# A change to a kernel

A Trainium2 kernel in raw Bass. Each change is traced through the code before it is run; then its result is given, and at the end why.

## The inputs

From the reference program:

~~~python
kernel_name = 'mk_gps_d1_gnn_r8_5c8d10'
~~~

The reference program's inputs, by name, type and shape:

~~~text
x: float32 [1250, 512]
src: int32 [40000]
dst: int32 [40000]
edge_weight1: float32 [40000, 1]
L0_gnn_eps: float32 [4]
L0_gnn_We: float32 [4, 1, 512]
L0_gnn_be: float32 [4, 512]
L0_gnn_W1: float32 [4, 512, 512]
L0_gnn_b1: float32 [4, 512]
L0_gnn_gamma: float32 [4, 512]
L0_gnn_beta: float32 [4, 512]
L0_gnn_W2: float32 [4, 512, 512]
L0_gnn_b2: float32 [4, 512]
L0_mix_Wq: float32 [512, 512]
L0_mix_bq: float32 [512]
L0_mix_Wk: float32 [512, 512]
L0_mix_bk: float32 [512]
L0_mix_Wv: float32 [512, 512]
L0_mix_bv: float32 [512]
L0_mix_Wp: float32 [512, 512]
L0_mix_bp: float32 [512]
L0_ffn_Ws: float32 [512, 8]
L0_ffn_bs: float32 [8]
L0_ffn_W1: float32 [8, 512, 256]
L0_ffn_b1: float32 [8, 256]
L0_ffn_W2: float32 [8, 256, 512]
L0_ffn_b2: float32 [8, 512]
~~~

## The kernel

This version passes the check below. Parts that the changes do not touch are left out, as marked.

~~~python
import concourse.bass as bass
from concourse import mybir
from contextlib import ExitStack
def build_gps_block(nc, io, out):
    f32, i32, b16 = mybir.dt.float32, mybir.dt.int32, mybir.dt.bfloat16
    ALU, ACT, AX = mybir.AluOpType, mybir.ActivationFunctionType, mybir.AxisListType
    P = 128
    N, D = io["x"].shape
    E = io["src"].shape[0]
    L = io["L0_gnn_W1"].shape[0]
    NE, _, F = io["L0_ffn_W1"].shape
    HD = D // 8
# ... lines 13 to 15 left out
    NT = -(-N // P)
# ... lines 17 to 37 left out
    MIXED = (1, 2, 3)
# ... lines 39 to 54 left out
    WIN = 32
    NW = -(-N // WIN)
    AW = N + WIN + 2
# ... lines 58 to 94 left out
    def step_tiles(l, j):
        if j == 0:
            return [(0, 0, chunks_of(l, 0).index(0))]
# ... lines 98 to 103 left out
    def done(l, j):
        return sum_order(l).index(j) + 1
    def l_sums(l, j):
        before = sum(len(parts_of(m, i)) for m in range(l) for i in range(NJ[m] - FINE))
# ... lines 108 to 181 left out
        at = KV0 + 5 * t // 2
# ... lines 183 to 192 left out
    for at, tiles in NORMS:
        pe_jobs[at] += [("norms", t) for t in tiles]
    dve_jobs[45].append(("norms", 0))
    for m, at in enumerate((3, 5, 7)):
# ... lines 197 to 217 left out
    def row_tile(l, t):
        return (t * SR, SR) if l < L - 1 else (t * P, rows(t))
    with ExitStack() as ctx:
        def sb(name, shape, dt=f32):
            return ctx.enter_context(nc.sbuf_tensor(name, shape, dt))
        def sem(name):
            return ctx.enter_context(nc.semaphore(name))
# ... lines 225 to 239 left out
        onehot = sb("onehot", [P, SLOTS, U, WIN])
        mix = sb("mix", [P, NT, D])
        aggT = sb("aggT", [P, KD, AW])
        xT = sb("xT", [P, KD, NT * P])
        rowbuf = xT[:, :, :].rearrange("p k n -> p (k n)").rearrange("p (t d) -> p t d", t=NT)
        aggflat = aggT[:, :, :].rearrange("p k n -> p (k n)")
# ... lines 246 to 251 left out
        pick_oh = [xT[:, 2 * b:2 * b + 2, 1024:1024 + SW // 2 * WIN] for b in range(2)]
# ... lines 253 to 263 left out
        at = NT * P // 2
# ... lines 265 to 270 left out
        at = (min(RING) - 1) * U * D
# ... lines 272 to 277 left out
        at = 2 * HALF
# ... lines 279 to 282 left out
        at = EXT
# ... lines 284 to 365 left out
        iota = sb("iota", [P, WIN])
# ... lines 367 to 376 left out
        eps1 = sb("eps1", [P, L])
# ... lines 378 to 386 left out
        group_sum = lg[:, :, :, :].rearrange("p a t e -> p (a t e)")[:, 0:KD * WIN].rearrange("p (a n) -> p a n", a=KD)
        NORM = KD * 2
        norms = lg[:, :, :, :].rearrange("p a t e -> p (a t e)")[:, KD * WIN:KD * WIN + NT * NORM].rearrange("p (t h) -> p t h", t=NT)
# ... lines 390 to 392 left out
        iota_i = parts[:, 0, P:P + WIN].bitcast(i32)
# ... lines 394 to 472 left out
        pick_relu = sem("pick_relu")
        pick_summed = sem("pick_summed")
        pick_out = sem("pick_out")
        pick_window = sem("pick_window")
        flushed = sem("flushed")
        slow_idx = sem("slow_idx")
        slow_got = sem("slow_got")
        slow_sum = sem("slow_sum")
        slow_relu = sem("slow_relu")
        slow_oh = sem("slow_oh")
        slow_win = sem("slow_win")
        slow_add = sem("slow_add")
        q_done = sem("q_done")
        k_done = sem("k_done")
        v_done = sem("v_done")
        mix_t = sem("mix_t")
        mix_exp = sem("mix_exp")
        q_ready = sem("q_ready")
        k_ready = sem("k_ready")
        v_ready = sem("v_ready")
        kv_done = sem("kv_done")
        kvblk_ready = sem("kvblk_ready")
        nd_done = sem("nd_done")
        att_ready = sem("att_ready")
        att_turned = sem("att_turned")
        att_columns = sem("att_columns")
        proj_done = sem("proj_done")
        mix_done = sem("mix_done")
        h_done = sem("h_done")
        h_stats = sem("h_stats")
        h_copied = sem("h_copied")
        slow_h = sem("slow_h")
        slow_hs = sem("slow_hs")
        slow_hc = sem("slow_hc")
        mm1_done = sem("mm1_done")
        shift_ready = sem("shift_ready")
        z_ready = sem("z_ready")
        mm2_done = sem("mm2_done")
        b2g_loaded = sem("b2g_loaded")
        biased = sem("biased")
# ... lines 513 to 518 stand in the diff
        logits_done = sem("logits_done")
        logits_copied = sem("logits_copied")
        logits_turned = sem("logits_turned")
        l_exp_in = sem("l_exp_in")
        l_exp = sem("l_exp")
        gate_ready = sem("gate_ready")
        consts_made = sem("consts_made")
        ffn_bias_loaded = sem("ffn_bias_loaded")
        rows_stored = sem("rows_stored")
        rank_done = sem("rank_done")
        places_ready = sem("places_ready")
        token_done = sem("token_done")
        token_ready = sem("token_ready")
        xg_got = [sem(f"xg_got{b}") for b in range(AHEAD)]
        xgT_done = sem("xgT_done")
        xgT_ready = sem("xgT_ready")
        hid_done = sem("hid_done")
        hid_sum = sem("hid_sum")
        hid_ready = sem("hid_ready")
        hidT_done = sem("hidT_done")
        hidT_ready = sem("hidT_ready")
        y_done = sem("y_done")
        y_out = sem("y_out")
        chances_ready = sem("chances_ready")
        chances_done = sem("chances_done")
        pads_out = sem("pads_out")
        block = ctx.enter_context(nc.Block())
        def rows_of(l, j):
            return short if j == 0 else slots[:, slot_of(l, j), :, :]
        def stored_by(t):
            return windows_stored[[t in g for g in STORED].index(True)]
        def by_tile(ap):
            return ap.rearrange("p (t n) -> p t n", n=P)
        def going_at(t):
            if t < SPARE:
                return going[t]
            return parts[:, t - SPARE, :] if t < SPARE + 2 else going[t - SPARE - 2]
        def split_before(l):
            return MIXED.index(l) * NT
# ... lines 558 to 564 left out
        turn_bank = (ps[4], ps[5], ps[7], ps[1])
        def take_bank(l, T):
            return ps[4 + T % TAKES]
# ... lines 568 to 577 left out
        def _(sp):
# ... lines 579 to 621 left out
            def edge_terms(l):
                sp.wait_ge(mm1_done, l * KD)
                sp.dma_start(we_bc[:, :], io["L0_gnn_We"].rearrange("l a d -> (l a) d")[bass.ds(l, 1), :].to_broadcast([P, D])).then_inc(we_loaded, 16)
                sp.dma_start(be_bc[:, :], io["L0_gnn_be"][bass.ds(l, 1), :].to_broadcast([P, D])).then_inc(be_loaded, 16)
# ... lines 626 to 630 left out
            def first_weights(l):
                sp.dma_start(w1[:, :, :], io["L0_gnn_W1"].rearrange("l (k p) n -> p (l k) n", p=P)[:, bass.ds(l * KD, KD), :]).then_inc(w1_loaded, 16)
            def store_table(l):
                for t in range(NT):
                    at, r = row_tile(l - 1, t)
                    sp.wait_ge(staged, (l - 1) * NT + t + 1)
# ... lines 637 to 645 left out
            def second_weights(l):
                sp.wait_ge(mm2_done, l * NT)
                sp.dma_start(b2g_bc, io["L0_gnn_b2"][bass.ds(l, 1), :].to_broadcast([P, D])).then_inc(b2g_loaded, 16)
                sp.dma_start(w2[:, :, :], io["L0_gnn_W2"].rearrange("l (k p) n -> p (l k) n", p=P)[:, bass.ds(l * KD, KD), :]).then_inc(w2_loaded, 16)
# ... lines 650 to 679 left out
            for t in range(NT):
                sp.wait_ge(staged, (L - 1) * NT + t + 1)
# ... lines 682 to 686 left out
        def _(gp):
# ... lines 688 to 693 left out
            gp.iota(iota_i[:, :], [[1, WIN]], base=0, channel_multiplier=0).then_inc(iota_made, 1)
# ... lines 695 to 697 left out
            def gather(to, done, idx):
                gp.indirect_dma_start(out=to, out_offset=None, in_=table[:, :],
                                      in_offset=bass.IndirectOffsetOnAxis(ap=idx, axis=0)).then_inc(done, 16)
# ... lines 701 to 749 left out
            for i in range(NS + BEHIND):
                if i < NS:
                    if i >= AHEAD:
                        gp.wait_ge(y_out, i - AHEAD + 1)
                    gp.indirect_dma_start(out=pairs[i % AHEAD], out_offset=None, in_=pair_table.rearrange("n a d -> n (a d)"),
                                          in_offset=bass.IndirectOffsetOnAxis(ap=token_i[:, i:i + 1], axis=0)).then_inc(xg_got[i % AHEAD], 16)
                if i >= BEHIND:
# ... lines 757 to 760 left out
                    gp.indirect_dma_start(out=out, out_offset=bass.IndirectOffsetOnAxis(ap=out_i[:, j:j + 1], axis=0), in_=yrow[j % len(yrow)],
                                          in_offset=None, bounds_check=N - 1, oob_is_err=False).then_inc(out_stored[j % len(yrow)], 16)
        @block.vector
        def _(v):
# ... lines 765 to 807 left out
            step(v.tensor_scalar(edge_rows[:, 0, :], edge_rows[:, 5, :], float(WIN), BIG, ALU.is_lt, ALU.mult))
# ... lines 809 to 822 left out
            v.memset(aggT[:, :, N:AW], 0.0)
            v.memset(xT[:, :, N:], 0.0)
            v.wait_ge(small_loaded, 128)
            step(v.tensor_scalar(eps1[:, :], eps_bc[:, :], 1.0, None, ALU.add))
            v.wait_ge(xnT_ready, NT)
            for k in range(KD):
                v.tensor_scalar(aggT[:, k, 0:N], xT[:, k, 0:N], eps1[:, 0:1], None, ALU.mult)
# ... lines 830 to 844 left out
            v.sem_inc(flushed)
            v.sem_inc(flushed)
            v.sem_inc(flushed)
            v.sem_inc(slow_add)
            v.sem_inc(prep_done)
            def one_hots(l, j):
# ... lines 851 to 858 left out
                if l in MIXED:
                    (c, u, _), w, uu = tiles[0], width_of(l), U // width_of(l)
                    step(v.tensor_tensor(onehot[:, k, :, :].rearrange("p (u c) n -> p u c n", c=w),
                                         iota[:, :].unsqueeze(1).unsqueeze(1).to_broadcast([P, uu, w, WIN]),
                                         relT[:, c:c + w, u:u + uu].rearrange("p c u -> p u c").unsqueeze(3).to_broadcast([P, uu, w, WIN]), ALU.is_equal))
                    return
                for u in sorted({u for _, u, _ in tiles}):
                    xs = [x for x, tile in enumerate(tiles) if tile[1] == u]
                    c, r = tiles[xs[0]][0], len(xs)
                    ins = v.tensor_tensor(onehot[:, k, xs[0]:xs[0] + r, :], iota[:, :].unsqueeze(1).to_broadcast([P, r, WIN]),
                                          relT[:, c:c + r, u].unsqueeze(2).to_broadcast([P, r, WIN]), ALU.is_equal)
# ... lines 870 to 888 left out
            def add_fine(l, j):
                f = fine_of(l, j)
                if f > 0:
                    one_hots(l, j)
                for p in range(PAIRS):
                    v.wait_ge(last_got[f][p], (l + 1) * PAIR * 16)
                    add_tiles(l, j, range(p * PAIR, (p + 1) * PAIR)).then_inc(last_summed, 1)
                    if p == 0:
                        flush_sets(l, j)
                    if p == 1:
                        flush_picked(l, j)
                if f == FINE - 1:
                    early_stats(l, sorted(EARLY_LAST.values()))
                    flush_set(l, NSET[l] - 1)
            def base_of(c):
                return v.value_load(base_i[0:1, c:c + 1], min_val=0, max_val=N - 1)
            def flush_set(l, s):
                bases = [base_of(c) for c in chunks_of(l, s)]
                v.wait_ge(window_done, SB[l] + s + 1)
                for i, c in enumerate(chunks_of(l, s)):
                    v.wait_ge(flushed, l * (NC + 1) + 3 + ORDER[l]["j", c])
                    at = aggT[:, :, bass.ds(bases[i], WIN)]
                    v.tensor_tensor(at, by_tile(ps[2])[:, :, i * WIN:(i + 1) * WIN], at, ALU.add).then_inc(flushed, 1)
            def flush_sets(l, j):
                for s in sets_at(l, j, FLUSH_BEHIND):
                    flush_set(l, s)
            def flush_pick(l, q):
                base = base_of(picked[q])
                v.wait_ge(pick_window, QB[l] + q + 1)
                v.wait_ge(flushed, l * (NC + 1) + 3 + ORDER[l]["q", q])
                at = aggT[:, :, bass.ds(base, WIN)]
                step(v.tensor_reduce(group_sum, pick_fold[:, :].rearrange("p (a g n) -> p a n g", a=KD, g=G), AX.X, ALU.add))
                v.tensor_tensor(at, group_sum, at, ALU.add).then_inc(flushed, 1)
            def flush_picked(l, j):
                if l in MIXED and fold_at(j - 1) is not None:
                    flush_pick(l, fold_at(j - 1))
            def early_stats(l, es):
                for e in es:
# ... lines 927 to 933 stand in the diff
                if QB[l] + q >= 2:
                    v.wait_ge(pick_summed, (QB[l] + q - 1) * SW)
                if q > 0:
                    picked_places(q)
                b = source_of(q)
                loads = MIXED.index(l) + 1 if q == 0 else MIXED.index(l) * (NQ // 2) + (q + 1) // 2
                v.wait_ge(pick_loaded[b], loads * 32)
                at = pick_src[b][0:SR, :]
                v.tensor_scalar(at, at, node_up[0:SR, :], None, ALU.is_equal).then_inc(pick_ready, 1)
            def messages(l):
                if l in MIXED:
                    v.wait_ge(terms_ready, l + 1)
                else:
                    v.wait_ge(we_loaded, 16)
                if l in MIXED:
# ... lines 949 to 954 stand in the diff
                    add_edges(l, AHEAD_STEPS)
                else:
                    add_edges(l, 0)
                    one_hots(l, 1)
                for j in range(1, NJ[l]):
                    whole = fine_of(l, j) is None
                    if whole:
                        if l not in MIXED or j > AHEAD_STEPS:
                            add_edges(l, j)
                        flush_sets(l, j)
                        flush_picked(l, j)
                        if l in MIXED and ready_at(j) is not None:
                            picked_ready(l, ready_at(j))
                        if l not in MIXED or j >= AHEAD_STEPS:
                            one_hots(l, j + 1)
                    else:
                        add_fine(l, j)
                    beside(l, j)
                    if whole:
                        early_stats(l, early_of(l, j - 1))
            def general(l):
                left = v.value_load(left_i[0:1, 0:1], min_val=0, max_val=1)
                with v.If(left > 0):
                    with v.Fori(0, NC) as c:
                        v.wait_ge(slow_got, (l * NC + c + 1) * U * 16)
                        for u in range(U):
                            ins = v.scalar_tensor_tensor(out=slots[:, 0, u, :], in0=we_bc[:, :], scalar=wT[:, bass.ds(c, 1), u:u + 1].rearrange("p a b -> p (a b)"),
                                                         in1=slots[:, 0, u, :], op0=ALU.mult, op1=ALU.add)
                        ins.then_inc(slow_sum, 1)
                        v.wait_ge(slow_add, (l * NC + c) * (2 * NW + 1) + 1)
                        v.tensor_copy(f_rem[:, :], remT[:, bass.ds(c, 1), :].rearrange("p a u -> p (a u)")).then_inc(slow_add, 1)
                        with v.Fori(0, NW) as w:
                            done = (l * NC + c) * (2 * NW + 1) + w * 2
                            v.wait_ge(slow_add, done + 2)
                            v.tensor_tensor(f_oh, iota[:, :].unsqueeze(1).to_broadcast([P, U, WIN]),
                                            f_rem[:, :].unsqueeze(2).to_broadcast([P, U, WIN]), ALU.is_equal).then_inc(slow_oh, 1)
                            v.wait_ge(slow_oh, (l * NC + c) * NW + w + 1)
                            v.tensor_scalar(f_rem[:, :], f_rem[:, :], float(WIN), None, ALU.subtract).then_inc(slow_add, 1)
                            v.wait_ge(slow_win, (l * NC + c) * NW + w + 1)
                            at = aggT[:, :, bass.ds(w * WIN, WIN)]
                            v.tensor_tensor(at, ps[0][:, 0:KD * WIN].rearrange("p (a b) -> p a b", a=KD), at, ALU.add).then_inc(slow_add, 1)
# ... lines 996 to 998 left out
            def batch_norm(l, base):
# ... lines 1000 to 1006 left out
                bstep(v.tensor_copy(cur[:, :, :], par[:, :, bass.ds(l * KD, KD)]))
# ... lines 1008 to 1031 left out
            def job(l, kind, i):
                if kind == "q":
# ... lines 1034 to 1036 left out
                    v.scalar_tensor_tensor(out=mix[:, tiles[0]:tiles[-1] + 1, f * P:(f + 1) * P], in0=by_tile(ps[3 + i % 3][:, 0:w]),
                                           scalar=bq_one[:, f:f + 1], in1=by_tile(att_exp[i % 2][:, 0:w]), op0=ALU.add, op1=ALU.max).then_inc(q_ready, 1)
# ... lines 1039 to 1093 left out
                if kind == "window" and i == 1:
                    v.tensor_scalar(by_chunk(edge_of[:, 1, QU:EU]), of_sorted(relT), float(WIN), None, ALU.is_lt)
                    v.tensor_scalar(by_chunk(edge_of[:, 1, 0:QU]), of_picked(relT), float(WIN), None, ALU.is_lt)
# ... lines 1097 to 1187 left out
                v.scalar_tensor_tensor(out=at, in0=by_chunk(edge_of[:, 5, 0:QU]), scalar=-BIG, in1=at, op0=ALU.mult, op1=ALU.add)
                for m, table_of in enumerate((idxT, remT, relT, wT)):
                    ins = v.tensor_copy(of_sorted(table_of), in_order[:, :, m, :])
                step(ins)
            def bias_row(l, t):
                r = row_tile(l, t)[1]
                v.wait_ge(mm2_done, l * NT + t + 1)
                at = (t * D + D - 1) // (NT * P)
                v.wait_ge(z_ready, l * NZ + (KD + 1 if t == 0 else 2 * KD + 1 + at))
                v.tensor_tensor(rowbuf[0:r, t, :], row_bank(t)[0:r, :], b2g_bc[0:r, :], ALU.add).then_inc(biased, 1)
            def stage_row(l, t):
                r = row_tile(l - 1, t)[1]
                v.wait_ge(biased, (l - 1) * NT + t + 1)
                if t >= SPARE + 2:
                    g = [t - SPARE - 2 in group for group in STORED].index(True)
                    v.wait_ge(windows_stored[g], (l + 1) * len(STORED[g]) * 16)
                v.scalar_tensor_tensor(out=going_at(t)[0:r, :], in0=rowbuf[0:r, t, :], scalar=0.0, in1=be_bc[0:r, :],
                                       op0=ALU.max, op1=ALU.add).then_inc(staged, 1)
            def leave_rest(l, t):
                r = row_tile(l - 1, t)[1]
                v.wait_ge(high_ready, split_before(l) + t + 1)
                if split_before(l) + t > 0:
                    v.wait_ge(pieces_ready, split_before(l) + t)
                v.tensor_tensor(rest[0:r, :], going_at(t)[0:r, :], pieces[0:r, t, 0, :], ALU.subtract).then_inc(rest_ready, 1)
            def last_piece(l, t):
                r = row_tile(l - 1, t)[1]
                v.wait_ge(mid_ready, split_before(l) + t + 1)
                v.tensor_tensor(pieces[0:r, t, 2, :], rest[0:r, :], pieces[0:r, t, 1, :], ALU.subtract).then_inc(pieces_ready, 1)
            def stage_rows(l):
                v.wait_ge(b2g_loaded, l * 16)
                for t in range(NT):
                    bias_row(l - 1, t)
                    if t == 0:
                        v.wait_ge(be_loaded, l * 16 + 16)
                    stage_row(l, t)
                    if t >= 2:
                        last_piece(l, t - 2)
                    if t >= 1:
# ... lines 1226 to 1244 stand in the diff
            n[0] += batch_norm(0, n[0])
            for l in MIXED:
                stage_rows(l)
                messages(l)
                general(l)
                if l == L - 1:
                    v.wait_ge(parts_done, JB[L])
                    step(v.memset(ws, 0.0))
                n[0] += batch_norm(l, n[0])
            v.wait_ge(b2g_loaded, L * 16)
            for t in range(NT):
                r = rows(t)
                bias_row(L - 1, t)
                v.wait_ge(biased, (L - 1) * NT + t + 1)
                v.scalar_tensor_tensor(out=mix[0:r, t, :], in0=rowbuf[0:r, t, :], scalar=0.0, in1=mix[0:r, t, :],
                                       op0=ALU.max, op1=ALU.add).then_inc(x2_ready, 1)
                v.wait_ge(x2_ready, t + 1)
                step(v.bn_stats(stats[0:r, t, :], mix[0:r, t, :]))
                step(v.bn_aggr(mv[0:r, t, :], stats[0:r, t, :]))
                for b, (t0, t1) in enumerate(NORMED):
                    if t == t1 - 1:
                        root_of_var(t0, t1, L + 2 + b)
                        if t1 < NT:
                            step(v.scalar_tensor_tensor(out=sc[:, 7, t0:t1], in0=mv[:, t0:t1, 0], scalar=-1.0, in1=sc[:, 3, t0:t1], op0=ALU.mult, op1=ALU.mult))
                            v.sem_inc(shift_ready)
            t0, t1 = NORMED[-1]
            v.wait_ge(staged, (L - 1) * NT + t0)
            for t in range(t0, t1):
                r = rows(t)
                v.tensor_scalar(ln_rows[t][0:r, :], mix[0:r, t, :], mv[0:r, t, 0:1], sc[0:r, 3, t:t + 1], ALU.subtract, ALU.mult).then_inc(staged, 1)
            tokens, tiles, first, end = [experts[:, m, :] for m in range(4)]
            lower = compared[:, 0:NE * NE].rearrange("p (e f) -> p e f", e=NE)
            below = compared[:, NE * NE:2 * NE * NE].rearrange("p (e f) -> p e f", e=NE)
            v.wait_ge(router_loaded, 32)
            v.tensor_scalar(rank_of[:, :], count[:, 0:NS], float(P), None, ALU.mult)
            v.tensor_scalar(sc[:, 6, 0:NE], iota[:, 0:NE], -1.0, float(NE), ALU.mult, ALU.add)
            v.memset(lg[:, 3, 0, :], 0.0)
# ... lines 1282 to 1360 left out
            for i in range(1, NS + 3):
                if i <= NS:
# ... lines 1363 to 1367 left out
                    v.tensor_tensor(hid[j % 2], ps[2 + j % 2][:, 0:F], b1_bc[:, bass.ds(expert[j], 1), :].rearrange("p a f -> p (a f)"), ALU.add).then_inc(hid_sum, 1)
# ... lines 1369 to 1374 left out
                if i >= 3:
# ... lines 1376 to 1379 left out
                    step(v.tensor_tensor(yrow[j % len(yrow)], ps[6 + j % 2][:, :], b2_bc[:, bass.ds(expert[j], 1), :].rearrange("p a d -> p (a d)"), ALU.add))
                    v.scalar_tensor_tensor(out=yrow[j % len(yrow)], in0=yrow[j % len(yrow)], scalar=slot_chance[:, j:j + 1], in1=x2g[j % AHEAD], op0=ALU.mult, op1=ALU.add).then_inc(y_out, 1)
        @block.scalar
        def _(a):
# ... lines 1384 to 1388 left out
            for t in range(NT):
                a.activation(xrow[:, t, :], xrow[:, t, :], ACT.Identity, bias=sc[:, 7, t:t + 1], scale=sc[:, 3, t:t + 1]).then_inc(ln_ready, 1)
# ... lines 1391 to 1395 left out
            def relu(l, j):
                for p, part in enumerate(parts_of(l, j)):
                    a.wait_ge(summed, l_sums(l, j) + p + 1)
                    at = rows_of(l, j)[:, part.start:part.stop, :]
                    a.activation(at, at, ACT.Relu).then_inc(relu_done, 1)
            def parts_copy(l, s):
                a.wait_ge(parts_done, JB[l] + done(l, last_step(l, s)))
                if SB[l] + s >= 2:
                    a.wait_ge(window_done, SB[l] + s - 1)
                q, b = slice(0, len(chunks_of(l, s)) * WIN), (SB[l] + s) % 2
                a.activation(parts[q, b, :], ps[b][q, :], ACT.Copy).then_inc(parts_out, 1)
            def relu_fine(l, j):
                f, k = fine_of(l, j), slot_of(l, j)
                for p in range(PAIRS):
                    a.wait_ge(last_summed, (l * FINE + f) * PAIRS + p + 1)
                    q = slice(p * PAIR, (p + 1) * PAIR)
                    a.activation(slots[:, k, q, :], slots[:, k, q, :], ACT.Relu).then_inc(last_relu, 1)
                if f > 0:
                    parts_copy(l, NSET[l] - 1)
                    early_copy(l, sorted(EARLY_LAST.values()))
            def early_copy(l, es):
                for e in es:
                    a.wait_ge(h_stats, early_before(l) + e + 1)
                    lo, w = HCUT[e // KD]
                    a.activation(xT[:, e % KD, lo:lo + w], early_bank(l, e)[:, 0:w], ACT.Copy).then_inc(h_copied, 1)
            def pick_relus(l, tiles):
                for T in tiles:
                    at = QB[l] * SW + T
                    a.wait_ge(taken, at + 1)
                    if at >= NH:
                        a.wait_ge(pick_summed, at - NH + 1)
                    if T == LATE:
                        a.wait_ge(pieces_ready, split_before(l) + NT)
                    a.activation(picks[T % NH], take_bank(l, T)[:, :], ACT.Relu).then_inc(pick_relu, 1)
            def high_piece(l, t):
                r = row_tile(l - 1, t)[1]
                a.wait_ge(staged, (l - 1) * NT + t + 1)
                a.activation(pieces[0:r, t, 0, :], going_at(t)[0:r, :], ACT.Copy).then_inc(high_ready, 1)
            def mid_piece(l, t):
# ... lines 1435 to 1451 stand in the diff
                    a.wait_ge(pick_window, QB[l] + q)
                a.activation(pick_parts, pick_bank[:, :], ACT.Copy).then_inc(pick_out, 1)
            def messages(l):
                if l in MIXED:
                    first_pieces(l)
                    tiles = tiles_of(l, 0)[0]
                    pick_relus(l, tiles[:FIRST_TAKES])
                    g = [SPARE in group for group in STORED].index(True)
                    a.wait_ge(windows_stored[g], (l + 1) * len(STORED[g]) * 16)
                if l in MIXED:
                    relu(l, 1)
                    pick_relus(l, tiles[FIRST_TAKES:])
                    relu(l, 2)
                    relu(l, 0)
                    pick_copy(l, 0)
                else:
                    relu(l, 0)
                for j in range(1, NJ[l]):
                    if fine_of(l, j) is not None:
                        beside(l, j)
                        relu_fine(l, j)
                        continue
                    if l not in MIXED or j >= AHEAD_STEPS:
                        relu(l, j)
                    for s in sets_at(l, j, COPY_BEHIND):
                        parts_copy(l, s)
                    beside(l, j)
                    early_copy(l, early_of(l, j - 1))
                    if l in MIXED:
                        first, later = tiles_of(l, j)
                        pick_relus(l, first)
                        if copy_at(j) is not None:
                            pick_copy(l, copy_at(j))
                        pick_relus(l, later)
            def general(l):
                a.wait_ge(left_known, 1)
                left = a.value_load(left_i[0:1, 0:1], min_val=0, max_val=1)
                with a.If(left > 0):
                    with a.Fori(0, NC) as c:
                        a.activation(idx_slot[:, :], idxT[:, bass.ds(c, 1), :].rearrange("p a u -> p (a u)"), ACT.Copy).then_inc(slow_idx, 1)
                        a.wait_ge(slow_sum, l * NC + c + 1)
                        a.activation(slots[:, 0, :, :], slots[:, 0, :, :], ACT.Relu).then_inc(slow_relu, 1)
# ... lines 1494 to 1498 left out
            def dense(l):
                root(l + 2, sc[:, 0, 0:KD], sc[:, 1, 0:KD])
                a.wait_ge(shift_ready, l + 1)
                for s, (lo, w) in enumerate(ZCUT):
                    for fo in range(KD):
                        h = xT[:, fo, lo:lo + w] if s < len(ZCUT) - 1 else late_bank(fo)[:, 0:w]
                        a.activation(zT[:, fo, lo:lo + w], h, ACT.Relu,
                                     bias=sc[:, 4, fo:fo + 1], scale=sc[:, 3, fo:fo + 1]).then_inc(z_ready, 1)
            def beside(l, j):
                for kind, i in act_jobs[j - 1] if l == 0 else beside_of(l, j):
                    if kind == "columns":
# ... lines 1510 to 1514 left out
                        a.activation(by_tile(mix[:, i, :])[:, :, 0:rows(i)], by_tile(pick_fold[:, :])[:, :, 0:rows(i)], ACT.Copy).then_inc(att_columns, 1)
# ... lines 1516 to 1518 left out
                    if kind == "q":
# ... lines 1520 to 1524 left out
                        a.activation(tmp, ps[3 + i % 3][:, 0:w], ACT.Relu, bias=bq_neg[:, f:f + 1], scale=-1.0).then_inc(mix_t, 1)
                        a.wait_ge(mix_t, i + 1)
                        a.activation(tmp, tmp, ACT.Exp, scale=-1.0).then_inc(mix_exp, 1)
                    if kind == "k":
# ... lines 1529 to 1534 left out
                        a.activation(tmp, ps[3][0:rows(i), :], ACT.Relu, scale=-1.0).then_inc(mix_t, 1)
                        a.wait_ge(mix_t, QS + i + 1)
                        a.activation(tmp, tmp, ACT.Exp, scale=-1.0).then_inc(mix_exp, 1)
# ... lines 1538 to 1541 left out
            for b, (t0, t1) in enumerate(NORMED[:-1]):
                root(L + 2 + b, sc[:, 0, t0:t1], sc[:, 1, t0:t1])
                a.wait_ge(shift_ready, L + 1 + b)
                for t in range(t0, t1):
                    a.activation(ln_rows[t], mix[:, t, :], ACT.Identity, bias=sc[:, 7, t:t + 1], scale=sc[:, 3, t:t + 1]).then_inc(staged, 1)
# ... lines 1547 to 1576 left out
        def _(pe):
# ... lines 1578 to 1602 left out
            def sum_tiles(l, j, xs):
                k, b = slot_of(l, j), (SB[l] + set_of(l, j)) % 2
                for x in xs:
                    c, u, g = step_tiles(l, j)[x]
                    ins = mm(ps[b][g * WIN:(g + 1) * WIN, :], onehot[:, k, x, :], rows_of(l, j)[:, x, :],
                             u == 0, u == U - 1 or c == 0)
                return ins
            def group_sums(l, j, places=()):
# ... lines 1611 to 1619 left out
                for T in places[len(parts_of(l, j)):]:
                    place_rows(l, T)
# ... lines 1622 to 1636 left out
            def fold_set(l, s):
                pe.wait_ge(parts_out, SB[l] + s + 1)
                pe.wait_ge(flushed, l * (NC + 1) + 3 + (ORDER[l]["j", chunks_of(l, s - 1)[-1]] + 1 if s > 0 else 0))
                q = slice(0, len(chunks_of(l, s)) * WIN)
# ... lines 1641 to 1646 left out
            def first_layer(l, s, fo, bank):
                lo, w = HCUT[s]
                for k in range(KD):
                    ins = mm(bank[:, 0:w], w1[:, k, fo * P:(fo + 1) * P], aggT[:, k, lo:lo + w], k == 0, k == KD - 1)
# ... lines 1651 to 1654 left out
            def early_sum(l, e):
                if e == 0:
                    pe.wait_ge(w1_loaded, l * 16 + 16)
                    if is_first(l):
                        pe.wait_ge(k_ready, NT)
                        pe.wait_ge(kvblk_ready, 1)
                    else:
                        pe.wait_ge(att_ready, NT)
                if e % KD == 0:
                    pe.wait_ge(flushed, l * (NC + 1) + 3 + whole_at(l, e // KD))
                if l in MIXED and e < BESIDE_FOLDS:
                    if e > 0:
                        pe.wait_ge(h_copied, early_before(l) + e)
                    picked_added(l, early_at(e))
                elif l in MIXED:
                    pe.wait_ge(pick_relu, QB[l + 1] * SW)
                    pe.wait_ge(pick_out, QB[l + 1])
                elif FIRST_ORDER[e] in FIRST_ORDER[:e]:
                    pe.wait_ge(h_copied, early_before(l) + max(x for x in range(e) if FIRST_ORDER[x] == FIRST_ORDER[e]) + 1)
                elif FIRST_ORDER[e] == 4:
                    pe.wait_ge(rel_ready, 1)
                first_layer(l, e // KD, e % KD, early_bank(l, e)).then_inc(h_done, 1)
            def picked_added(l, j):
                q = max(x for x in range(NQ) if fold_step(x) < j)
                pe.wait_ge(flushed, l * (NC + 1) + 4 + ORDER[l]["q", q])
            def take_rows(l, T):
                q, s = divmod(T, SW)
                at = QB[l] * SW + T
                if s == 0:
                    pe.wait_ge(pick_ready, QB[l] + q + 1)
                if at >= TAKES:
                    pe.wait_ge(pick_relu, at - TAKES + 1)
                if q == 0:
                    pe.wait_ge(pieces_ready, split_before(l) + s + 1)
                for a in range(SPLIT):
                    ins = mm(take_bank(l, T)[:, :], pick_src[source_of(q)][0:SR + SPLIT, s * P:(s + 1) * P], pieces[0:SR + SPLIT, s, a, :],
                             a == 0, a == SPLIT - 1)
                ins.then_inc(taken, 1)
            def place_rows(l, T):
                q, s = divmod(T, SW)
                g, start, stop = (LANE if q < 1 else LATER_LANE)[s]
# ... lines 1696 to 1701 stand in the diff
            def fold_picked(l, q):
                pe.wait_ge(pick_out, QB[l] + q + 1)
                pe.wait_ge(flushed, l * (NC + 1) + 3 + (ORDER[l]["q", q - 1] + 1 if q > 0 else 0))
                done = sum(1 for e in range(BESIDE_FOLDS) if early_at(e) < fold_step(q))
                if done:
                    pe.wait_ge(h_copied, early_before(l) + done)
                done = [i for j in range(1, fold_step(q)) for kind, i in beside_at(l, j) if kind != "columns"]
                if done:
                    pe.wait_ge(att_ready if l == 1 else mix_done, done[-1] + 1)
                for m in range(KD):
                    ins = pe.transpose(pick_fold[:, m * P:(m + 1) * P], pick_parts[:, m * P:(m + 1) * P], ident[:, :])
                ins.then_inc(pick_window, 1)
            def messages(l):
                if l in MIXED:
                    pe.wait_ge(flushed, l * (NC + 1) + 3)
                    pe.wait_ge(weight_row, (MIXED.index(l) + 1) * 16)
                    tiles = tiles_of(l, 0)[0]
                    for at in range(0, FIRST_TAKES, 3):
                        for T in tiles[at:at + 3]:
                            take_rows(l, T)
                        for T in tiles[max(at - 3, 0):at]:
                            place_rows(l, T)
                if l in MIXED:
                    group_sums(l, 1)
                    for T in tiles[FIRST_TAKES:NEXT_TAKES]:
                        take_rows(l, T)
                    for T in tiles[FIRST_TAKES - 3:FIRST_TAKES]:
                        place_rows(l, T)
                    for T in tiles[NEXT_TAKES:]:
                        take_rows(l, T)
                    for T in tiles[FIRST_TAKES:NEXT_TAKES]:
                        place_rows(l, T)
                    group_sums(l, 2)
                    for T in tiles[NEXT_TAKES:]:
                        place_rows(l, T)
                group_sums(l, 0)
                for j in range(1, NJ[l] - 1):
                    if fine_of(l, j) is not None:
# ... lines 1740 to 1744 left out
                    for T in first:
                        take_rows(l, T)
                    if l not in MIXED or j >= AHEAD_STEPS:
                        group_sums(l, j, places)
                    else:
                        for T in places:
                            place_rows(l, T)
                    fold_sets(l, j)
                    if l in MIXED:
                        if fold_at(j) is not None:
                            fold_picked(l, fold_at(j))
                        for T in later:
                            take_rows(l, T)
                    beside(l, j)
                    early_sums(l, j)
            def general(l):
                with pe.Fori(0, NC) as c:
                    pe.wait_ge(slow_relu, l * NC + c + 1)
                    pe.sem_inc(gather_go)
                    with pe.Fori(0, NW) as w:
                        pe.wait_ge(slow_oh, (l * NC + c) * NW + w + 1)
                        for q in range(KD):
                            for u in range(U):
                                ins = mm(ps[0][:, q * WIN:(q + 1) * WIN], slots[:, 0, u, q * P:(q + 1) * P], f_oh[:, u, :], u == 0, u == U - 1)
# ... lines 1769 to 1881 left out
                if kind == "order":
                    for u in range(U):
                        pe.wait_ge(marked, i * U + u + 1)
                        ins = mm(ps[7][:, i * 4 * U:(i + 1) * 4 * U], order_marks[i][:, u, :],
                                 order_values[:, i * U + u, :, :].rearrange("p v k -> p (v k)"), u == 0, u == U - 1)
                    ins.then_inc(list_done, 1)
                if kind == "list":
                    if i > 0:
                        pe.wait_ge(lists_read, i)
                    for u in range(U):
                        pe.wait_ge(marked, (SORTED + i) * U + u + 1)
                        ins = mm(ps[4][0:3 * SW, 0:P], values[:, i * U + u, :, :].rearrange("p v s -> p (v s)"), marks[:, u, :], u == 0, u == U - 1)
                    ins.then_inc(list_done, 1)
                if kind == "turn":
                    pe.wait_ge(lists_ready, 1)
                    for q in range(NQ):
                        ins = pe.transpose(ps[4][:, q * SW:(q + 1) * SW], listed[0:SW, q, :], ident[0:SW, 0:SW])
                    ins.then_inc(rel_turned, 1)
            def dense(l):
                pe.wait_ge(flushed, (l + 1) * (NC + 1) + 2)
                pe.wait_ge(h_copied, early_before(l) + min(EARLY_LAST.values()) + 1)
                for fo in range(KD):
                    first_layer(l, EC, fo, late_bank(fo)).then_inc(mm1_done, 1)
                pe.wait_ge(h_copied, early_before(l) + NE1)
                pe.wait_ge(w2_loaded, l * 16 + 16)
                for t in range(NT):
                    at, r = row_tile(l, t)
                    if t >= 4:
                        pe.wait_ge(biased, l * NT + t - 3)
                    s = 0 if t == 0 else 1 + min((at + r - 1) // 512, 2)
                    assert at + r <= sum(ZCUT[s])
                    for k in range(KD):
                        if t % 4 == 0 or t == 1:
                            pe.wait_ge(z_ready, l * NZ + s * KD + k + 1)
                        ins = mm(row_bank(t)[0:r, :], zT[:, k, at:at + r], w2[:, k, :], k == 0, k == KD - 1)
                    ins.then_inc(mm2_done, 1)
                if l < L - 1:
                    columns_of(l)
# ... lines 1920 to 1926 stand in the diff
                        ins = pe.transpose(turn_bank[t % 4][:, c * P:c * P + r], rowbuf[0:r, t, c * P:(c + 1) * P], ident[0:r, 0:r])
                    ins.then_inc(rowT, 1)
            for l in range(L):
                messages(l)
                last_step_and_general(l)
                dense(l)
            pe.wait_ge(router_loaded, 32)
            def norm_columns(t):
                r = rows(t)
                pe.wait_ge(staged, (L - 1) * NT + t + 1)
                if t >= 4:
                    pe.wait_ge(lnT_out, t - 3)
                for c in range(KD):
                    ins = pe.transpose(norm_bank(t)[:, c * P:c * P + r], ln_rows[t][0:r, c * P:(c + 1) * P], ident[0:r, 0:r])
                ins.then_inc(lnT, 1)
            def expert_logits(s):
                lo, w = CUT[s]
                pe.wait_ge(biased, L * NT)
                pe.wait_ge(lnT_out, TILES_OF_CUT[s][-1] + 1)
                for k in range(KD):
                    ins = mm(expert_bank[s][k * WIN:(k + 1) * WIN, 0:w], ws[:, k, :], zT[:, k, lo:lo + w], True, True)
                ins.then_inc(logits_done, 1)
            def row_logits(s):
                pe.wait_ge(logits_copied, s + 1)
                if s > 0:
                    pe.wait_ge(lnT_out, 6 + s)
                for i, t in enumerate(TILES_OF_CUT[s]):
                    ins = pe.transpose(logit_bank[s][0:rows(t), i * P:(i + 1) * P], logitT[s][:, i * P:i * P + rows(t)], ident[:, :])
                ins.then_inc(logits_turned, 1)
            for t in range(6):
                norm_columns(t)
            expert_logits(0)
            norm_columns(6)
            norm_columns(7)
            row_logits(0)
            norm_columns(8)
            expert_logits(1)
            norm_columns(9)
# ... lines 1965 to 1983 left out
            for i in range(NS + 3):
# ... lines 1985 to 1992 left out
                if 1 <= i <= NS:
# ... lines 1994 to 1998 left out
                    for k in range(KD):
                        ins = mm(o, xgT[j % 2][:, k * P:(k + 1) * P], ew1[:, bass.ds(expert[j], 1), k, :].rearrange("p a f -> p (a f)"), k == 0, k == KD - 1)
# ... lines 2001 to 2009 left out
                if i >= 3:
# ... lines 2011 to 2014 left out
                    for f in range(KF):
                        ins = mm(ps[6 + j % 2][:, :], hidT[j % 2][:, f * P:(f + 1) * P], ew2[:, bass.ds(expert[j], 1), f, :].rearrange("p a d -> p (a d)"), f == 0, f == KF - 1)
# ... lines 2017 to 2033 left out
~~~

## The check

Each version is built for the chip and then run in the instruction-level simulator with its race detector on. The run must end, and the outputs must be finite and agree with the reference within bounds. A version can fail by a data race, a semaphore race, a deadlock, NaN or inf, wrong values, a read of memory that it has not written, or a refusal by the build. The simulator fills memory that was never written with NaN and refuses most reads of bytes that still belong to an earlier tile.

## Change 1, to the kernel above

~~~diff
--- before.py
+++ after.py
@@ -513,6 +513,8 @@
         agg_init = sem("agg_init")
         rowT = sem("rowT")
         staged = sem("staged")
+        row_cut = sem("row_cut")
+        first_placed = sem("first_placed")
         x2_ready = sem("x2_ready")
         lnT = sem("lnT")
         lnT_out = sem("lnT_out")
@@ -927,7 +929,7 @@
                     v.wait_ge(h_done, early_before(l) + e + 1)
                     v.bn_stats(stats[:, e % KD * NH_CUTS + e // KD, :], early_bank(l, e)[:, 0:HCUT[e // KD][1]]).then_inc(h_stats, 1)
             def picked_places(q):
-                v.tensor_tensor(pick_oh[q % 2].rearrange("p a (s n) -> p a s n", n=WIN),
+                return v.tensor_tensor(pick_oh[q % 2].rearrange("p a (s n) -> p a s n", n=WIN),
                                 iota[:, :].unsqueeze(1).unsqueeze(1).to_broadcast([P, 2, SW // 2, WIN]),
                                 slot_rel[:, q, :].rearrange("p (a s) -> p a s", a=2).unsqueeze(3).to_broadcast([P, 2, SW // 2, WIN]), ALU.is_equal)
             def picked_ready(l, q):
@@ -949,6 +951,9 @@
                     for j in range(1, AHEAD_STEPS):
                         one_hots(l, j)
                         add_edges(l, j)
+                        if j == 1:
+                            v.wait_ge(rowT, l * NT)
+                            picked_places(0).then_inc(first_placed, 1)
                     picked_ready(l, 1)
                     add_edges(l, 0)
                     one_hots(l, AHEAD_STEPS)
@@ -1226,19 +1231,9 @@
                         leave_rest(l, t - 1)
                     if t == 4:
                         picked_ready(l, 0)
-                for t in range(NT):
-                    at, r = row_tile(l - 1, t)
-                    v.wait_ge(rowT, (l - 1) * NT + t + 1)
-                    if t == NT - 1:
-                        picked_places(0)
-                    v.tensor_scalar(aggT[:, :, at:at + r], by_tile(turn_bank[t % 4][:, :])[:, :, 0:r], 0.0, eps1[:, bass.ds(l, 1)],
-                                    ALU.max, ALU.mult).then_inc(agg_init if t < NT - 1 else flushed, 1)
-                    if t == 1:
-                        last_piece(l, NT - 2)
-                    if t == 2:
-                        leave_rest(l, NT - 1)
-                    if t == 4:
-                        last_piece(l, NT - 1)
+                last_piece(l, NT - 2)
+                leave_rest(l, NT - 1)
+                last_piece(l, NT - 1)
             messages(0)
             general(0)
             left_edges()
@@ -1435,17 +1430,31 @@
                 r = row_tile(l - 1, t)[1]
                 a.wait_ge(rest_ready, split_before(l) + t + 1)
                 a.activation(pieces[0:r, t, 1, :], rest[0:r, :], ACT.Copy).then_inc(mid_ready, 1)
+            def cut_row(l, t):
+                r = row_tile(l - 1, t)[1]
+                a.wait_ge(staged, (l - 1) * NT + t + 1)
+                a.activation(rowbuf[0:r, t, :], rowbuf[0:r, t, :], ACT.Relu).then_inc(row_cut, 1)
+            def begin_sums(l, t):
+                at, r = row_tile(l - 1, t)
+                a.wait_ge(rowT, (l - 1) * NT + t + 1)
+                a.activation(aggT[:, :, at:at + r], by_tile(turn_bank[t % 4][:, :])[:, :, 0:r], ACT.Identity,
+                             scale=eps1[:, l:l + 1]).then_inc(agg_init if t < NT - 1 else flushed, 1)
             def terms_copy(l):
                 a.wait_ge(we_loaded, l * 16 + 16)
                 a.activation(terms_bank(l)[:, :], we_bc[:, :], ACT.Copy).then_inc(terms_ready, 1)
             def first_pieces(l):
                 high_piece(l, 0)
+                cut_row(l, 0)
                 for t in range(1, NT):
                     high_piece(l, t)
+                    cut_row(l, t)
                     mid_piece(l, t - 1)
                     if t == 1:
                         terms_copy(l)
-                mid_piece(l, NT - 1)
+                for t in range(NT):
+                    begin_sums(l, t)
+                    if t == 2:
+                        mid_piece(l, NT - 1)
             def pick_copy(l, q):
                 a.wait_ge(pick_summed, (QB[l] + q + 1) * SW)
                 if QB[l] + q >= 1:
@@ -1696,6 +1705,8 @@
                 pe.wait_ge(pick_relu, QB[l] * SW + T + 1)
                 if s == 0 and QB[l] + q > 0:
                     pe.wait_ge(pick_out, QB[l] + q)
+                if T == 0:
+                    pe.wait_ge(first_placed, MIXED.index(l) + 1)
                 a, m = divmod(s, SW // 2)
                 mm(pick_bank[g * WIN:(g + 1) * WIN, :], pick_oh[q % 2][:, a, m * WIN:(m + 1) * WIN], picks[T % NH],
                    start, stop).then_inc(pick_summed, 1)
@@ -1920,7 +1931,7 @@
             def columns_of(l):
                 for t in range(NT):
                     r = row_tile(l, t)[1]
-                    pe.wait_ge(biased, l * NT + max(t + 1, 8))
+                    pe.wait_ge(row_cut, l * NT + max(t + 1, 8))
                     if t >= 4:
                         pe.wait_ge(agg_init, l * (NT - 1) + t - 3)
                     for c in range(KD):
~~~

### Trace

1. The hunks in order.
 - Two semaphores, `row_cut` and `first_placed`.
 - `picked_places` returns its instruction.
 - Vector `messages` gains a `rowT` wait and `picked_places(0)` after `add_edges(l, 1)`.
 - `stage_rows` loses the loop that filled `aggT` from `turn_bank`. The three last piece calls remain.
 - Scalar gains `cut_row` (Relu in place on `rowbuf`) and `begin_sums` (`turn_bank` to `aggT`, increments `agg_init` or `flushed`). `first_pieces` calls both.
 - PE `place_rows` waits on `first_placed` at T == 0.
 - `columns_of` waits on `row_cut` in place of `biased`.

2. Does `cut_row` overwrite a row that is still read? It waits for `staged` at (l-1)*NT+t+1. That increment sits on the `stage_row` instruction, which reads `rowbuf[0:r, t, :]`. `stage_row` itself waited for `biased`, so the row is written before Relu reads it. The only printed later reader of a raw row is the transpose, which now wants the cut row. Relu, then a transpose, then the scale gives the old max(x, 0) times `eps1`. Values agree.

3. Is the loss of `biased` in `columns_of` covered? PE in layer l waits for `row_cut >= l*NT + max(t+1, 8)`. In layer index 0 the scalar side runs `first_pieces(1)`, whose `cut_row(1, t)` takes the semaphore from 0 to NT. Trip t=0 needs 8, trip t=8 needs 9, and the last trip needs NT. Layers 1 and 2 start at NT and 2*NT, and `columns_of` runs only for l < L-1. Eight cuts imply eight stagings and hence eight `biased`, so the bank protection by 8 is retained through the chain. The Trainium skill describes ScalarE as a strict FIFO queue; each cut also carries its own completion increment.

4. Is each turn bank free when PE reuses it? At t=4 PE waits `agg_init >= l*(NT-1)+1`, which `begin_sums(l+1, 0)` supplies after reading `turn_bank[0]`. At the last t the demand is NT-4 of the NT-1 increments. The last four banks are covered by the first line of PE `messages`, `pe.wait_ge(flushed, l * (NC + 1) + 3)`, since the last `begin_sums` gives that increment and follows the others on its queue. Thus `take_rows` cannot write `ps[4]` under a scalar read.

5. `flushed` now has two incrementing engines. Can a wait be met by the wrong one? For l=1, the vector gives 3 + NC in layer 0. PE `dense(0)` waits for (NC+1)+2, the same number, before its columns. The scalar increment follows `rowT`, so it makes (NC+1)+3. Vector `flush_pick` and `flush_set` wait for that plus ORDER before each increment. The two sources are therefore in a chain. The old `aggT` contents were read by PE `first_layer` earlier in `dense`, so the scalar overwrite is also ordered, and vector additions wait for `flushed`.

6. `pick_oh[0]` lies in `xT[:, 0:2, 1024:...]`, which is also bytes of `rowbuf`. Moving its write could destroy rows not yet transposed. `v.wait_ge(rowT, l * NT)` requires all NT transposes of layer l-1; for l=1 that is NT. Each row's cut precedes its transpose too. The reader on PE waits `first_placed >= MIXED.index(l)+1`, that is 1, 2, 3, at T == 0. T is local to the layer, and later placements follow on PE, so one wait per layer suffices provided T=0 comes first in `tiles`, which the order `tiles[max(at - 3, 0):at]` suggests. `pick_oh[1]` is written in `picked_ready(l, 1)`, after j == 1 and on the same queue, hence after the same `rowT` wait.

7. Can the new waits close a cycle? The last scalar trips run as follows: `mid_piece(NT-2)` at t=NT-1, then `begin_sums` 0, 1, 2, then `mid_piece(NT-1)`. Vector `last_piece(NT-2)` needs `mid_ready` NT-1, already issued; `leave_rest(NT-1)` needs `high_ready` NT and that piece, both available. `begin_sums(2)` needs `rowT` 3, and PE's first three transposes need only `row_cut` 8. So `rest_ready` NT and `rowT` 3 both arrive, scalar goes on, and `last_piece(NT-1)` completes. PE transposes 4 and later wait only for scalar.

8. Then the vector waits `terms_ready`, supplied inside the scalar loop at t=1, and runs `one_hots(l, 1)` and `add_edges(l, 1)` before placing. PE at `place_rows(l, 0)` now waits for that. Does `add_edges(l, 1)` need PE progress past it? The body of `add_edges` and the step gathers stand in omitted lines. The printed stores depend on `staged`, which is already supplied, and the scalar `relu(l, 1)` comes after `add_edges`. The printed lines give no backward edge.

9. What else did the removed vector loop's `rowT` waits protect? `one_hots(l, 1)` and `add_edges(l, 1)` now may overlap the transposes. Those read `rowbuf` and `ident`, not `onehot` or the edge slots. PE's reads of `zT` and `w2` ended by `mm2_done`, which the last `bias_row` awaited. The vector read of `terms_bank` previously came after all turns, so that content already had to survive them; the two cannot share a bank.

10. Could `rest` alias `aggT`, which would expose `last_piece(NT-1)` to `begin_sums(3)` and beyond? The vector loop formerly ran that piece after tile 4. `aggflat` exists, but what is carved from it and where `rest` lies are omitted, so this stays open without evidence of a fault.

11. Operands: `eps1[:, l:l+1]` is a [P, 1] pointer scale, as ACTIVATE takes. It was written by the vector at the start and reaches scalar through `staged`. The output is [P, KD, r] and the input `by_tile(...)[:, :, 0:r]` has the same shape. ScalarE may read PSUM. A Relu in place on SBUF also occurs in `relu`. All r rows and columns read were written by the transposes.

12. No failure follows from the printed lines. The riskiest new access is `picked_places(0)` over the bytes of `rowbuf`; the line `v.wait_ge(rowT, l * NT)` closes it on the write side and `first_placed` on the read side. The remaining risk lies in hidden aliasing of `rest` or hidden waits around the step-1 gather. The forecast is that the version passes.

Verdict before the run: it passes the check (chance of passing: 80 in 100).

### Result

The version passed the check. It also gave the right result on a Trainium2 chip.

## Why change 1 passed

A near version failed with a data race:

~~~text
RaceCondition: Single-core race (core 0)
READ(xT) without proper synchronization with prior op WRITE(xT) which is DVE instruction #896, but this READ is only synchronized with DVE instructions through #887.
Prior Instruction I-6422 : DVE TensorTensor wait:S[rowT]>=10 out=[dt.float32@xT_set+1024:[[5120, 128], [1280, 2], [1, 160]]] in=[dt.float32@iota_set:[[32, 128], [0, 2], [0, 5], [1, 32]], dt.float32@slot_rel_set:[[130, 128], [1, 10], [0, 32]]] op=AluOpType.is_equal 
[cut]
~~~

From that version to this one:

~~~diff
--- before.py
+++ after.py
@@ -515,4 +515,5 @@
         staged = sem("staged")
         row_cut = sem("row_cut")
+        first_placed = sem("first_placed")
         x2_ready = sem("x2_ready")
         lnT = sem("lnT")
@@ -929,5 +930,5 @@
                     v.bn_stats(stats[:, e % KD * NH_CUTS + e // KD, :], early_bank(l, e)[:, 0:HCUT[e // KD][1]]).then_inc(h_stats, 1)
             def picked_places(q):
-                v.tensor_tensor(pick_oh[q % 2].rearrange("p a (s n) -> p a s n", n=WIN),
+                return v.tensor_tensor(pick_oh[q % 2].rearrange("p a (s n) -> p a s n", n=WIN),
                                 iota[:, :].unsqueeze(1).unsqueeze(1).to_broadcast([P, 2, SW // 2, WIN]),
                                 slot_rel[:, q, :].rearrange("p (a s) -> p a s", a=2).unsqueeze(3).to_broadcast([P, 2, SW // 2, WIN]), ALU.is_equal)
@@ -953,5 +954,5 @@
                         if j == 1:
                             v.wait_ge(rowT, l * NT)
-                            picked_places(0)
+                            picked_places(0).then_inc(first_placed, 1)
                     picked_ready(l, 1)
                     add_edges(l, 0)
@@ -1705,4 +1706,6 @@
                 if s == 0 and QB[l] + q > 0:
                     pe.wait_ge(pick_out, QB[l] + q)
+                if T == 0:
+                    pe.wait_ge(first_placed, MIXED.index(l) + 1)
                 a, m = divmod(s, SW // 2)
                 mm(pick_bank[g * WIN:(g + 1) * WIN, :], pick_oh[q % 2][:, a, m * WIN:(m + 1) * WIN], picks[T % NH],
~~~

The easiest place to break was the moved `picked_places(0)`. It used to stand before the last vector `tensor_scalar` of the turn loop, whose increment was `flushed`; PE opens its mixed `messages` with a wait on `flushed`, so the one-hots were covered. That last increment is now the scalar engine's `begin_sums`, which says nothing about the vector write, and the write comes later, after `add_edges(l, 1)`.

The lines that keep it right are `picked_places(0).then_inc(first_placed, 1)` and, under `if T == 0:`, `pe.wait_ge(first_placed, MIXED.index(l) + 1)`. The near version lacks both. Its message names the DVE TensorTensor at `xT_set+1024` with `rowT` >= 10, which is `v.wait_ge(rowT, l * NT)` at l = 1 with NT = 10, and two halves of 160 = 5 * 32 elements, the shape of `pick_oh[0]`. The READ is synchronized only through DVE #887, short of #896. The reader is likely the `place_rows` matmul; the message as printed does not name it.

The rule, from the message and code: a PE read needs to be ordered after the vector write, directly or through another engine, as by a wait that the write, or a later vector compute instruction, increments. The write side is held by `rowT`, since `pick_oh[0]` shares `xT` with `rowbuf`. The near version on a chip: not run.

The trace in hindsight. The forecast was right. Step 6 decided it, with step 12 naming the same access and both its waits: 1, 2, 3 for the three mixed layers match the one increment per layer. The counts recheck: NT-4 `agg_init` at the last turn, and NC+3 `flushed` before the scalar's increment in layer 1. Step 6 took from the loop order that T = 0 is placed first; steps 8 and 10 rested on left-out lines (`add_edges`, the place of `rest`). The simulator's pass settles these for the check: no cycle and no reported race. The trace named the `flushed` hand-over in step 5 but did not say that it had also covered `picked_places(0)`.

To carry over. When a semaphore's increment moves from one engine to another, list every earlier write on the old engine that the increment also covered for a reader. Check that each such write, if it is still there, is covered for the reader, as by a wait on its own increment, on that of a later compute instruction of its engine, or through another engine.
